# A change to a kernel

A Trainium2 kernel in raw Bass. Each change is traced through the code before it is run; then its result is given, and at the end why.

## The inputs

The reference program's inputs, by name, type and shape:

~~~text
x: float32 [4096, 128]
adj: float32 [4096, 4096]
L0_gnn_W: float32 [128, 128]
L0_gnn_B: float32 [128]
L1_gnn_gat_W: float32 [3, 128, 128]
L1_gnn_gat_a: float32 [3, 256, 1]
L1_gnn_edge_Wih: float32 [384, 128]
L1_gnn_edge_Whh: float32 [384, 128]
L1_gnn_edge_bih: float32 [384]
L1_gnn_edge_bhh: float32 [384]
L1_gnn_node_Wih: float32 [384, 128]
L1_gnn_node_Whh: float32 [384, 128]
L1_gnn_node_bih: float32 [384]
L1_gnn_node_bhh: float32 [384]
~~~

## The kernel

This version passes the check below. Parts that the changes do not touch are left out, as marked.

~~~python
from contextlib import ExitStack
import concourse.bass as bass
from concourse import mybir
F32 = mybir.dt.float32
BF16 = mybir.dt.bfloat16
FP8 = mybir.dt.float8e4
U32 = mybir.dt.uint32
I32 = mybir.dt.int32
U8 = mybir.dt.uint8
ALU = mybir.AluOpType
ACT = mybir.ActivationFunctionType
AX = mybir.AxisListType.X
P = 128
# ... lines 14 to 17 left out
CAND = 8 * SEG
SLOTS = 16
CHUNKS = 5
# ... lines 21 to 23 left out
RKEY, RROW, RSLOT, RVAL = 0, 1, 2, 3
REC = 4
RECS = REC * CHUNKS + 1
HEADS = 3
ROW = P + 3
HALF = P // 2
HALF_EDGES = EDGES // 2
WINDOWS = 6
EPS = 1e-5
BIG = 9e15
FP8_ONE = 56
class Chain:
    def __init__(self, eng, sem):
        self.eng, self.sem, self.n = eng, sem, 0
# ... lines 38 to 40 left out
    def mark(self, ins):
        self.n += 1
        ins.then_inc(self.sem, 1)
    def wait(self):
        self.eng.wait_ge(self.sem, self.n)
    def link(self, ins):
        self.mark(ins)
        self.wait()
# ... lines 49 to 74 left out
def spread(ap, axis, shape):
    return ap.unsqueeze(axis).broadcast_to(shape)
# ... lines 77 to 83 left out
        def sb(name, shape, dt, ctx=root):
            return ctx.enter_context(nc.sbuf_tensor(name, shape, dt))
        def ps(name, shape, dt, ctx=root):
            return ctx.enter_context(nc.psum_tensor(name, shape, dt))
        def sem(name, ctx):
            return root.enter_context(nc.semaphore(name))
# ... lines 90 to 99 left out
        m["before"] = sb("before", [P, P], F32)
        m["own"] = sb("own", [P, 1], F32)
        m["first"] = sb("first", [P, 1], F32)
# ... lines 103 to 176 left out
        dve.tensor_scalar(m["first"][:, :], m["own"][:, :], float(HALF), float(HALF_EDGES), ALU.is_ge, ALU.mult)\
# ... lines 178 to 181 left out
def extract(nc, ctx, sb, ps, sem, m, x_d, adj_d):
# ... lines 183 to 185 left out
    S = sb("S", [P, 2, CHUNKS + 1, P], F32, ctx)
# ... lines 187 to 221 left out
    s_dist = sem("s_dist", ctx)
# ... lines 223 to 257 left out
    def _(pool):
# ... lines 259 to 266 left out
        def step(t, b, h):
            if not early(t, 2):
# ... lines 269 to 273 left out
                for c in range(CHUNKS):
                    at = RROW * CHUNKS + c
# ... lines 276 to 298 left out
    def _(dve):
        ch = Chain(dve, s_v)
        def step(t, b, h):
# ... lines 302 to 308 left out
            shape = [P, CHUNKS, CAND]
# ... lines 310 to 336 left out
            if scanned or packed:
                ch.wait()
# ... lines 339 to 341 left out
            if scanned:
# ... lines 343 to 345 left out
                ch.wait()
                dve.sem_inc(s_cnt, 1)
            if packed:
                ch.wait()
# ... lines 350 to 356 left out
            ch.wait()
# ... lines 358 to 364 left out
            if packed:
                ch.wait()
# ... lines 367 to 371 left out
                ch.mark(dve.tensor_scalar(pay[:, b, BASE:BASE + 1], psB[:, 0:1], m["first"][:, :], None, ALU.add))
# ... lines 373 to 375 left out
            ch.wait()
# ... lines 377 to 382 left out
            if packed:
                ch.wait()
# ... lines 385 to 388 left out
            ch.wait()
# ... lines 390 to 394 left out
            if scanned:
                dve.wait_ge(s_dist, t + 1)
                dve.sem_inc(s_gv, 1)
                dve.tensor_scalar(Q[:, :], Q[:, :], half[:, :], None, ALU.is_lt)
                ch.wait()
# ... lines 400 to 417 left out
    def _(act):
# ... lines 419 to 431 left out
        def keep(t, g):
# ... lines 433 to 436 left out
            act.activation(m["maskT"][:, 8 * g:8 * g + 8, bass.ds(t * P, P)],
                           psT[:, g % 2, :].rearrange("p (j i) -> p j i", i=P), ACT.Copy,
                           scale=float(FP8_ONE)).then_inc(s_mask, 1)
        def expo(t, b):
            act.wait_ge(s_q, t + 1)
            act.sem_inc(s_ga, 1)
            act.activation(e[:, b, :], q[:, b, :], ACT.Exp, scale=-2.0).then_inc(s_exp, 1)
        def keep_sum(t, b):
# ... lines 445 to 447 left out
            act.activation(m["yT"][:, t, :], psY[:, b, 0:P], ACT.Copy).then_inc(s_y, 1)
        def step(t, b, h):
# ... lines 450 to 457 left out
            if not over(t, NT):
                act.wait_ge(s_mid, t + 1)
                act.sem_inc(s_ga, 1)
                act.activation(Q[:, :], m["iota"][:, :], ACT.Abs, bias=middle[:, :]).then_inc(s_dist, 1)
# ... lines 462 to 464 left out
    def _(pe):
        def turn(t, b, h):
# ... lines 467 to 511 left out
def first_norm(nc, root, ctx, sb, ps, sem, m, d, table_d, padded_d):
    FOUR = 4
# ... lines 514 to 523 left out
    w["H"] = sb("H", [P, NT, P], F32, root)
    w["mv"] = sb("mv_all", [P, NT, 2], F32, root)
    w["rstd"] = sb("rstd", [P, NT], F32, root)
    m["power"] = sb("power", [P, FOUR], F32, root)
    s_var, s_sd, s_pow = sem("s_var", ctx), sem("s_sd", ctx), sem("s_pow", ctx)
# ... lines 529 to 539 left out
    H = w["H"]
# ... lines 541 to 543 left out
    st = sb("st", [P, FOUR, 6], F32, ctx)
    mv = sb("mv", [P, FOUR, 2], F32, ctx)
# ... lines 546 to 569 left out
    s_ch = sem("s_ch2", ctx)
# ... lines 571 to 589 left out
    def _(sp):
        sp.dma_start(w["W0"][:, :], d["L0_gnn_W"]).then_inc(s_w0, 16)
        sp.dma_start(B0[:, :], d["L0_gnn_B"].partition_broadcast(P)).then_inc(s_w0, 16)
        def load(g, b, h):
# ... lines 594 to 596 left out
            sp.dma_start(H[:, bass.ds(g * FOUR, FOUR), :], rows_of(d["x"], g)).then_inc(s_x[b], 16)
        all_groups(sp, load)
        def store(g, b, h):
            sp.wait_ge(s_h, g + 1)
            sp.sem_inc(s_gs, 1)
            sp.dma_start(rows_of(table_d, g), H[:, bass.ds(g * FOUR, FOUR), :]).then_inc(s_tab[b], 16)
# ... lines 603 to 608 left out
    def _(pool):
# ... lines 610 to 614 left out
        pool.memset(m["power"][:, :], -0.5).then_inc(s_pow, 1)
        pool.wait_ge(s_pow, 1)
        def power(g, b, h):
            pool.wait_ge(s_var, g + 1)
            pool.sem_inc(s_gp, 1)
            four = w["rstd"][:, bass.ds(g * FOUR, FOUR)]
            pool.tensor_tensor(four, four, m["power"][:, :], ALU.pow).then_inc(s_sd, 1)
# ... lines 622 to 628 left out
    def _(act):
        def fetch(g, b, h):
# ... lines 631 to 633 left out
            act.activation(yb[:, b, :, :], m["yT"][:, bass.ds(g * FOUR, FOUR), :], ACT.Copy).then_inc(s_yb, 1)
        all_groups(act, fetch)
        def copy(g, b, h):
            act.wait_ge(s_ht, g + 1)
            act.sem_inc(s_ga, 1)
            act.activation(hT[:, bass.ds(g * FOUR, FOUR), :], psM[:, b, :, :], ACT.Copy).then_inc(s_htc, 1)
        all_groups(act, copy)
    @block.tensor
    def _(pe):
# ... lines 643 to 666 left out
        def turn(g, b):
# ... lines 668 to 671 left out
            for j in range(FOUR):
                last = pe.transpose(psM[:, b, j, :], H[:, g * FOUR + j, :], m["ident"][:, :])
# ... lines 674 to 680 left out
        def step(g, b, h):
            turn(g, b)
# ... lines 683 to 689 left out
    def _(dve):
        ch = Chain(dve, s_ch)
# ... lines 692 to 696 left out
        def biased(g, b, h):
            dve.wait_ge(s_x[b], 16 * (h + 1))
            dve.sem_inc(s_gv, 1)
            for j in range(FOUR):
                row = H[:, g * FOUR + j, :]
# ... lines 702 to 704 left out
        def rows(g, b, h, last_one=False):
# ... lines 706 to 709 left out
            four = H[:, bass.ds(g * FOUR, FOUR), :]
# ... lines 711 to 713 left out
            ch.wait()
            dve.sem_inc(s_pre, 1)
            for j in range(FOUR):
                last = dve.bn_stats(st[:, j, :], w["H"][:, g * FOUR + j, :])
            ch.link(last)
            for j in range(FOUR):
                last = dve.bn_aggr(mv[:, j, :], st[:, j, :])
            ch.link(last)
            dve.tensor_copy(w["mv"][:, bass.ds(g * FOUR, FOUR), :], mv[:, :, :])
            dve.tensor_scalar(w["rstd"][:, bass.ds(g * FOUR, FOUR)], mv[:, :, 1], EPS, None, ALU.add)\
                .then_inc(s_var, 1)
# ... lines 725 to 730 left out
        bias = Chain(dve, s_bc)
        dve.wait_ge(s_bl, 16 * len(bias_loads))
        dve.tensor_tensor(bsum[:, :], bi[:, :], bh[:, :], ALU.add)
        bias.link(dve.tensor_tensor(bi[:, :], bi[:, :], bh[:, :], ALU.add))
        for j in range(3):
            bias.link(dve.tensor_copy(parts[:, j, :], bi[:, :]))
            if j < 2:
                bias.link(dve.tensor_tensor(bi[:, :], bi[:, :], parts[:, j, :], ALU.subtract))
# ... lines 739 to 743 left out
        def normalise(g, b, h):
            for j in range(FOUR):
                t = g * FOUR + j
                last = dve.tensor_scalar(w["H"][:, t, :], w["H"][:, t, :], w["mv"][:, t, 0:1],
# ... lines 748 to 750 left out
        for i, (_, key, j) in enumerate(names):
# ... lines 752 to 756 left out
        bias.link(dve.tensor_scalar(w["bias8"][:, :, :], columns, 0.5, None, ALU.mult))
        dve.tensor_copy(w["bias8"][:, :, 2:3], columns[:, :, 2:3])
    return w
def edge_tables(sb, ctx):
    e = {}
    e["idx"] = sb("idx_all", [P, NT, CHUNKS], U32, ctx)
    e["row"] = sb("row_all", [P, NT, WINDOWS], F32, ctx)
# ... lines 764 to 768 left out
def logits(nc, ctx, sb, ps, sem, m, w, e, table_d):
    M9 = 3 * HEADS
    W = 512
    GROUPS, WIDE = 4, 32
# ... lines 773 to 798 left out
    def _(dve):
        ch = Chain(dve, s_c3)
# ... lines 801 to 808 left out
        def record(at):
            return m["rec_all"][:, :, at * CHUNKS:(at + 1) * CHUNKS]
# ... lines 811 to 813 left out
        dve.tensor_scalar(e["row"][:, :, 3:6], record(RROW)[:, :, 2:5], -float(HALF), None, ALU.add)
        dve.tensor_tensor(e["slot"][:, :, :, :], spread(spread(m["iota"][:, 1:SLOTS + 1], 1, [P, CHUNKS, SLOTS]),
                                                        1, [P, NT, CHUNKS, SLOTS]),
                          spread(record(RSLOT), 3, [P, NT, CHUNKS, SLOTS]), ALU.is_equal)
        ch.wait()
        dve.scalar_tensor_tensor(e["idx"][:, :, :], none[:, :, :], -1.0, record(RKEY), ALU.add, ALU.add)
        dve.scalar_tensor_tensor(e["mid"][:, :], e["half"][:, :], 0.5, m["ends"][:, :], ALU.add, ALU.subtract)
        ch.link(dve.tensor_tensor(e["nb"][:, :, :], spread(m["halves"][:, :], 1, [P, NT, SLOTS]),
                                  spread(e["half"][:, :], 2, [P, NT, SLOTS]), ALU.is_lt))
# ... lines 823 to 829 left out
    def _(pe):
# ... lines 831 to 838 left out
        for r in range(ROUNDS):
            for j in range(NT):
                for q in range(GROUPS):
                    at = (r * GROUPS + q) * W
                    last = pe.matmul(psU[q * WIDE:(q + 1) * WIDE, r, :], parts[:, j, :],
                                     m["maskT"][:, j, at:at + W].bitcast(FP8),
# ... lines 845 to 850 left out
    def _(act):
        for r in range(ROUNDS):
            act.wait_ge(s_u, r + 1)
            act.activation(U[:, r, :], psU[:, r, :], ACT.Copy).then_inc(s_uc, 1)
# ... lines 855 to 863 left out
def carve(region):
    at = [0]
    def place(*shape, dt=F32):
        n = 4
        for x in shape:
            n *= x
        ap = region[:, at[0]:at[0] + n].bitcast(dt)
        at[0] += n
        assert at[0] <= region.shape[1]
        if len(shape) == 2:
            return ap.rearrange("p (a b) -> p a b", b=shape[1])
        if len(shape) == 3:
            return ap.rearrange("p (a b c) -> p a b c", b=shape[1], c=shape[2])
        if len(shape) == 4:
            return ap.rearrange("p (a b c e) -> p a b c e", b=shape[1], c=shape[2], e=shape[3])
        return ap
    return place
class Gru:
    def __init__(self, tag, ctx, place, ps, sem, m, w, hb, supT, s_h, s_supc):
        self.m, self.w, self.hb, self.supT = m, w, hb, supT
        self.s_h, self.s_supc = s_h, s_supc
# ... lines 885 to 893 left out
        self.st = place(6)
        self.mv = place(bufs, 2)
# ... lines 896 to 902 left out
        self.s_nsc = sem("s_nsc" + tag, ctx)
# ... lines 904 to 908 left out
        self.s_var = sem("s_var3" + tag, ctx)
        self.s_root = sem("s_root" + tag, ctx)
        self.s_out = sem("s_rows" + tag, ctx)
    def turn_h(self, pe, t, b, landed):
        pe.wait_ge(self.s_h[b], landed)
        if not (isinstance(t, int) and t < 1):
            pe.wait_ge(self.s_nsc, t)
        pe.sem_inc(self.s_gt, 1)
        pe.transpose(self.psH, self.hb[:, b, :], self.m["ident"][:, :]).then_inc(self.s_ht, 1)
    def copy_h(self, act, t, b):
        act.wait_ge(self.s_ht, t + 1)
        act.sem_inc(self.s_ga, 1)
        act.activation(self.hT[:, b, :], self.psH, ACT.Copy).then_inc(self.s_htc, 1)
    def support(self, pe, t, b):
        pe.wait_ge(self.s_supc, t + 1)
        pe.wait_ge(self.s_htc, t + 1)
        pe.sem_inc(self.s_gt, 1)
        for k in range(HEADS):
            last = pe.matmul(self.psN, self.w["gatW"][:, k, :], self.supT[:, b, k + 1, :],
                             start=(k == 0), stop=(k == HEADS - 1))
        last.then_inc(self.s_ns, 1)
    def copy_support(self, act, t, b):
        act.wait_ge(self.s_ns, t + 1)
        act.sem_inc(self.s_ga, 1)
        act.activation(self.nsT[:, b, :], self.psN, ACT.Copy, scale=1.0 / HEADS).then_inc(self.s_nsc, 1)
# ... lines 934 to 944 left out
    def from_supports(self, pe, t, b):
        pe.wait_ge(self.s_nsc, t + 1)
# ... lines 947 to 951 left out
    def tanh_rz(self, act, t, b):
        act.wait_ge(self.s_gru, t + 1)
        act.sem_inc(self.s_ga, 1)
        act.activation(self.g1[:, b, :, :], self.psG[:, b, :, 0:2 * P], ACT.Tanh, scale=0.5).then_inc(self.s_g1, 1)
# ... lines 956 to 959 left out
    def n_input(self, dve, ch, t, b, part):
# ... lines 961 to 966 left out
        elif part == 1:
            ch.wait()
            dve.scalar_tensor_tensor(nn[:, :, :], nn[:, :, :], 0.5, psG[:, :, 2 * P:3 * P],
                                     ALU.mult, ALU.add).then_inc(self.s_nn, 1)
    def blend(self, dve, ch, t, b, landed, part):
        m, w, hb = self.m, self.w, self.hb
        g1, nt, df, oo, st, mv = self.g1[:, b], self.nt[:, b], self.df, self.oo, self.st, self.mv[:, b, :]
        if part == 0:
# ... lines 975 to 977 left out
            ch.mark(dve.tensor_tensor(df[:, :, :], spread(hb[:, b, :], 1, [P, 2, P]), nt[:, :, :], ALU.subtract))
            return
        ch.wait()
        if part == 1:
            ch.mark(dve.scalar_tensor_tensor(df[:, :, :], g1[:, :, P:2 * P], 1.0, df[:, :, :], ALU.add, ALU.mult))
        elif part == 2:
            ch.mark(dve.scalar_tensor_tensor(df[:, :, :], df[:, :, :], 0.5, nt[:, :, :], ALU.mult, ALU.add))
        elif part == 3:
            ch.mark(dve.tensor_tensor(oo[:, :], df[:, 0, :], df[:, 1, :], ALU.add))
        elif part == 4:
            ch.mark(dve.scalar_tensor_tensor(w["H"][:, t, :], oo[:, :], m["rec_all"][:, t, RECS - 1:RECS],
                                             hb[:, b, :], ALU.mult, ALU.add))
        elif part == 5:
            dve.sem_inc(self.s_res, 1)
            ch.mark(dve.bn_stats(st[:, :], w["H"][:, t, :]))
        elif part == 6:
            ch.mark(dve.bn_aggr(mv, st[:, :]))
        elif part == 7:
            dve.tensor_scalar(self.root[:, b, :], mv[:, 1:2], EPS, None, ALU.add).then_inc(self.s_var, 1)
    def power(self, pool, t, b):
        pool.wait_ge(self.s_var, t + 1)
        pool.sem_inc(self.s_gp, 1)
        pool.tensor_tensor(self.root[:, b, :], self.root[:, b, :], self.m["power"][:, 0:1], ALU.pow)\
            .then_inc(self.s_root, 1)
    def normalise(self, dve, t, b):
        dve.wait_ge(self.s_root, t + 1)
        dve.sem_inc(self.s_gv, 1)
        dve.tensor_scalar(self.w["H"][:, t, :], self.w["H"][:, t, :], self.mv[:, b, 0:1], self.root[:, b, :],
                          ALU.subtract, ALU.mult).then_inc(self.s_out, 1)
def attention(nc, ctx, sb, ps, sem, m, w, e, padded_d, out):
    place = carve(m["maskT"][:, :, :].rearrange("p a b -> p (a b)"))
    K4 = HEADS + 1
    C = CHUNKS
    GB = 8
# ... lines 1012 to 1023 stand in the diff
    Q = [place(EDGES // 2).bitcast(BF16) for _ in range(3)]
    EO = place(2, C, HEADS * SLOTS)
    L = place(2, HEADS, SLOTS)
# ... lines 1027 to 1033 left out
    pe3 = place(2, C * HEADS)
    vr = place(2, C * HEADS)
    coef = place(2, C * HEADS)
    supT = place(3, K4, WIDE)
# ... lines 1038 to 1041 left out
    nn = place(2, WIDE)
    nt = place(2, WIDE)
    df = place(2, WIDE)
    both = place(WIDE)
# ... lines 1046 to 1054 stand in the diff
    psM = ps("psM3", [P, 512], F32, ctx)
    psN = ps("psN3", [P, WIDE], F32, ctx)
    psR = ps("psR3", [P, WIDE], F32, ctx)
    psZ = ps("psZ3", [P, WIDE], F32, ctx)
    psI = ps("psI3", [P, WIDE], F32, ctx)
# ... lines 1060 to 1068 stand in the diff
     s_o, s_tr, s_fin, s_var, s_root, s_shift, s_rows) = (sem(n + "4", ctx) for n in names)
    block = ctx.enter_context(nc.Block())
    def value(t, c):
        return m["rec_all"][:, t, RVAL * C + c:RVAL * C + c + 1]
    def chunk_of(v):
        return v if v < SIDE else v - 1
    def landed(t):
        return 16 * C * (t // GB + 1)
    def nth(k, j):
        return 2 * k + j + 1
    def h_of(k):
        a, n = batches[k]
        return hT[:, a:a + n, :].rearrange("p t i -> p (t i)")
    def width(k):
        return batches[k][1] * P
    @block.sync
    def _(sp):
        for k, (a, n) in enumerate(batches):
            sp.wait_ge(s_rows, k + 1)
            sp.dma_start(out[a * P:(a + n) * P, :].rearrange("(t p) c -> p t c", p=P),
                         H[:, a:a + n, :]).then_inc(s_stored, 16)
# ... lines 1090 to 1096 stand in the diff
                pool.wait_ge(s_le, t - GB + 1)
            for c in range(C):
                pool.indirect_dma_start(G[:, t % GB, c, :], None, padded_d[:, :],
                                        bass.IndirectOffsetOnAxis(ap=e["idx"][:, t, c:c + 1], axis=0))\
                    .then_inc(s_gath[t % GB], 16)
# ... lines 1102 to 1113 stand in the diff
        ch = Chain(dve, s_ch)
        by_head = [P, HEADS, SLOTS]
        def one_hot(t):
# ... lines 1117 to 1122 stand in the diff
            dve.wait_ge(s_gath[t % GB], landed(t))
            if t >= 2:
                dve.wait_ge(s_l, t - 1)
            shape = [P, C, HEADS, SLOTS]
            dve.tensor_tensor(EO[:, t % 2, :, :].rearrange("p c (k s) -> p c k s", s=SLOTS),
                              spread(e["slot"][:, t, :, :], 2, shape),
                              spread(G[:, t % GB, :, P:ROW], 3, shape), ALU.mult).then_inc(s_eo, 1)
        def near_edges(t):
            dve.wait_ge(s_dist, t + 1)
            dve.tensor_scalar(Q[t % 3][:, :], Q[t % 3][:, :], e["half"][:, t:t + 1], None, ALU.is_lt)\
                .then_inc(s_near, 1)
        def softmax(t, part):
            b = t % 2
            if part == 0:
                dve.wait_ge(s_l, t + 1)
                ch.mark(dve.tensor_tensor(L[:, b, :, :],
                                          psL[:, 0:HEADS * SLOTS].rearrange("p (k s) -> p k s", s=SLOTS),
                                          spread(e["nb"][:, t, :], 1, by_head), ALU.add))
            elif part == 1:
                ch.wait()
                ch.mark(dve.tensor_reduce(mrd[:, b, 0:HEADS], L[:, b, :, :], AX, ALU.max))
            elif part == 2:
                ch.wait()
                dve.tensor_tensor(L[:, b, :, :], L[:, b, :, :], spread(mrd[:, b, 0:HEADS], 2, by_head),
                                  ALU.subtract).then_inc(s_lgt, 1)
            elif part == 3:
                dve.wait_ge(s_p, t + 1)
                ch.mark(dve.tensor_reduce(den[:, b, :], E[:, b, :, :], AX, ALU.add))
            elif part == 4:
                ch.wait()
                ch.mark(dve.reciprocal(mrd[:, b, HEADS:2 * HEADS], den[:, b, :]))
        def split(t, part):
            b = t % 2
            ch.wait()
# ... lines 1157 to 1160 left out
            elif part == 1:
                ch.mark(dve.tensor_tensor(rest[:, b, :], mrd[:, b, :], parts[b][:, 0, :], ALU.subtract))
            elif part == 2:
                ch.mark(dve.tensor_copy(parts[b][:, 1, :], rest[:, b, :]))
            elif part == 3:
                dve.tensor_tensor(parts[b][:, 2, :], rest[:, b, :], parts[b][:, 1, :], ALU.subtract)\
                    .then_inc(s_pn, 1)
        def edges_of(x, b):
            return x[:, b, :].rearrange("p (c k) -> p c k", k=HEADS)
        def coefficients(t, part):
# ... lines 1171 to 1176 left out
            elif part == 1:
                dve.wait_ge(s_mr, t + 1)
                dve.tensor_tensor(edges_of(le, b), G[:, t % GB, :, P:ROW], me[:, :, 0:HEADS], ALU.subtract)\
                    .then_inc(s_le, 1)
            elif part == 2:
                ch.mark(dve.tensor_tensor(edges_of(vr, b), me[:, :, HEADS:2 * HEADS],
                                          spread(m["rec_all"][:, t, RVAL * C:(RVAL + 1) * C], 2, [P, C, HEADS]),
# ... lines 1184 to 1202 stand in the diff
            if part == 0:
                dve.wait_ge(s_gr, nth(k, j))
                dve.wait_ge(s_hnb, nth(k, j))
                if k:
                    dve.wait_ge(s_nt, nth(k - 1, j))
                dve.scalar_tensor_tensor(nn[:, j, 0:n], gr[:, j, 0:n], 1.0, hn[:, j, 0:n], ALU.add, ALU.mult)\
                    .then_inc(s_na, 1)
            else:
                dve.wait_ge(s_na, nth(k, j))
                dve.wait_ge(s_in, nth(k, j))
                dve.tensor_tensor(nn[:, j, 0:n], nn[:, j, 0:n], psI[:, 0:n], ALU.add).then_inc(s_nn, 1)
        def blend(k, j, part):
            n = width(k)
            if part == 0:
                dve.wait_ge(s_nt, nth(k, j))
                ch.mark(dve.tensor_tensor(df[:, j, 0:n], h_of(k), nt[:, j, 0:n], ALU.subtract))
            else:
                dve.wait_ge(s_gz, nth(k, j))
                ch.wait()
                dve.scalar_tensor_tensor(df[:, j, 0:n], gz[:, j, 0:n], 1.0, df[:, j, 0:n], ALU.add, ALU.mult)\
                    .then_inc(s_ee, 1)
        def collect(k, part):
# ... lines 1225 to 1227 left out
            elif part == 1:
                dve.wait_ge(s_ee, nth(k, 1))
                ch.mark(dve.tensor_tensor(both[:, 0:n], df[:, 0, 0:n], df[:, 1, 0:n], ALU.add))
            else:
                if k:
                    dve.wait_ge(s_tr, k)
                ch.wait()
                dve.scalar_tensor_tensor(oT[:, 0:n], both[:, 0:n], 0.5, total[:, 0:n], ALU.mult, ALU.add)\
                    .then_inc(s_o, 1)
        def rows_of(k, i, part):
            a, n = batches[k]
            h = H[:, a + i, :]
# ... lines 1240 to 1242 left out
                                                ALU.mult, ALU.add)
                ch.mark(last)
            elif part == 1:
                ch.wait()
# ... lines 1247 to 1289 stand in the diff
                    yield
                    collect(k, 0)
                    yield
                    collect(k, 1)
# ... lines 1294 to 1305 stand in the diff
            if now:
                softmax(t, 0)
            next(work, None)
            if now:
# ... lines 1310 to 1343 left out
        for t in range(LAST + 1):
            step(t)
    @block.scalar
    def _(act):
        def distances(t):
            if t >= 3:
                act.wait_ge(s_me, t - 2)
            act.activation(Q[t % 3][:, :], m["iota"][:, :], ACT.Abs, bias=e["mid"][:, t:t + 1]).then_inc(s_dist, 1)
        def node_sum(t):
            act.wait_ge(s_hot, t + 1)
            if t >= 2:
                act.wait_ge(s_sup, t - 1)
            for v in range(WINDOWS):
# ... lines 1357 to 1368 stand in the diff
            return w["bias8"][:, j, g:g + 1]
        def keep_support(k):
# ... lines 1371 to 1377 stand in the diff
            act.wait_ge(s_r, nth(k, j))
            if k:
                act.wait_ge(s_na, nth(k - 1, j))
            act.activation(gr[:, j, 0:n], psR[:, 0:n], ACT.Tanh, bias=bias(j, 0), scale=0.5).then_inc(s_gr, 1)
        def from_state(k, j):
            n = width(k)
            act.wait_ge(s_hn, nth(k, j))
            if k:
                act.wait_ge(s_na, nth(k - 1, j))
            act.activation(hn[:, j, 0:n], psH[:, 0:n], ACT.Identity, bias=bias(j, 3), scale=0.5).then_inc(s_hnb, 1)
        def update_gate(k, j):
            n = width(k)
            act.wait_ge(s_z, nth(k, j))
            if k:
                act.wait_ge(s_ee, nth(k - 1, j))
            act.activation(gz[:, j, 0:n], psZ[:, 0:n], ACT.Tanh, bias=bias(j, 1), scale=0.5).then_inc(s_gz, 1)
        def new_state(k, j):
            n = width(k)
            act.wait_ge(s_nn, nth(k, j))
            if k:
                act.wait_ge(s_o, k)
            act.activation(nt[:, j, 0:n], nn[:, j, 0:n], ACT.Tanh, bias=bias(j, 2)).then_inc(s_nt, 1)
        def normalise(k):
# ... lines 1401 to 1408 stand in the diff
                act.wait_ge(s_lgt, t + 1)
                act.activation(E[:, t % 2, :, :], L[:, t % 2, :, :], ACT.Exp).then_inc(s_p, 1)
            if 2 <= t < NT + 2:
                keep_sums(t - 2)
            if 1 <= t <= NT:
                b = (t - 1) % 2
# ... lines 1415 to 1441 stand in the diff
        def row_logits(t):
            pe.wait_ge(s_eo, t + 1)
            pe.wait_ge(s_hot, t + 1)
            if t >= 1:
                pe.wait_ge(s_lgt, t)
            for v in range(WINDOWS):
                side = v // SIDE
                last = pe.matmul(psL[side * HALF:(side + 1) * HALF, 0:HEADS * SLOTS], R[:, t % 4, v, :],
                                 EO[:, t % 2, chunk_of(v), :], start=(v % SIDE == 0), stop=(v % SIDE == SIDE - 1))
            last.then_inc(s_l, 1)
# ... lines 1452 to 1457 stand in the diff
            for v in range(WINDOWS):
                side = v // SIDE
                last = pe.matmul(psS[:, side * wide:(side + 1) * wide], G[:, t % GB, chunk_of(v), 0:P],
                                 S[:, t % 2, v, :], start=(v % SIDE == 0), stop=(v % SIDE == SIDE - 1))
            last.then_inc(s_sup, 1)
        def to_edges(t):
            pe.wait_ge(s_pn, t + 1)
            pe.wait_ge(s_near, t + 1)
# ... lines 1466 to 1472 left out
        def gate(psum, k, j, g, of_h, of_x, done):
            n = width(k)
            x = nsT[:, 0:n] if j else supT[:, k % 3, 0, 0:n]
            if of_h:
                last = pe.matmul(psum[:, 0:n], w["hh"][:, j, g * P:(g + 1) * P], h_of(k), start=True, stop=not of_x)
# ... lines 1478 to 1488 stand in the diff
            last.then_inc(s_ns, 1)
        def reset_gate(k, j):
            if nth(k, j) > 1:
                pe.wait_ge(s_gr, nth(k, j) - 1)
            if j:
                pe.wait_ge(s_nsc, k + 1)
            gate(psR, k, j, 0, True, True, s_r)
        def update_gate(k, j):
            if nth(k, j) > 1:
                pe.wait_ge(s_gz, nth(k, j) - 1)
            gate(psZ, k, j, 1, True, True, s_z)
        def from_state(k, j):
            if nth(k, j) > 1:
                pe.wait_ge(s_hnb, nth(k, j) - 1)
            gate(psH, k, j, 2, True, False, s_hn)
        def from_input(k, j):
            if nth(k, j) > 1:
                pe.wait_ge(s_nn, nth(k, j) - 1)
# ... lines 1507 to 1516 stand in the diff
        def step(t):
            if t < NT:
                row_logits(t)
            if 1 <= t <= NT:
# ... lines 1521 to 1542 stand in the diff
    step(0)
    with eng.Fori(1, NT) as t:
        step(t)
class DenseSum:
# ... lines 1547 to 1552 left out
    def turn(self, pe, src, n, multiply):
        for c in range(NT // 4):
            for j in range(4):
                at = (4 * c + j) * P
                last = pe.transpose(self.psT[:, j, :], src[:, at:at + P], self.m["ident"][:, :])
# ... lines 1558 to 1563 left out
    def copy(self, act, n):
        for c in range(NT // 4):
            act.wait_ge(self.s_turned, n * (NT // 4) + c + 1)
            act.sem_inc(self.s_ga, 1)
            act.activation(self.T[:, :, :], self.psT[:, :, :], ACT.Copy).then_inc(self.s_copied, 1)
def weights_dense(nc, ctx, sb, ps, sem, m, x_d, adj_d):
    place = carve(m["maskT"][:, :, :].rearrange("p a b -> p (a b)"))
    A, B, X = place(N), place(N), place(NT, P)
    s_x, s_a, s_q, s_e, s_wt, s_sum, s_y, s_ch = (
# ... lines 1573 to 1589 left out
    def _(dve):
        ch = Chain(dve, s_ch)
# ... lines 1592 to 1607 left out
    def _(act):
        def step(t):
            act.wait_ge(s_q, t + 1)
            act.sem_inc(s_ga, 1)
            act.activation(B[:, :], B[:, :], ACT.Exp, scale=-2.0).then_inc(s_e, 1)
# ... lines 1613 to 1615 left out
            act.activation(m["yT"][:, t, :], psY[:, 0:P], ACT.Copy).then_inc(s_y, 1)
        tile_by_tile(act, step)
    @block.tensor
    def _(pe):
        pe.wait_ge(s_x, 16)
        def step(t):
# ... lines 1622 to 1625 left out
            ds.turn(pe, A, t, lambda j, block_t, first, last: pe.matmul(
                psY[:, 0:P], X[:, j, :], block_t, start=first, stop=last)).then_inc(s_sum, 1)
        tile_by_tile(pe, step)
def logits_dense(nc, ctx, sb, ps, sem, m, w, adj_d, logit_d):
    place = carve(m["maskT"][:, :, :].rearrange("p a b -> p (a b)"))
# ... lines 1631 to 1634 left out
    s_a, s_m, s_u, s_e6, s_t, s_tc, s_out, s_ch = (
# ... lines 1636 to 1653 left out
    def _(dve):
        ch = Chain(dve, s_ch)
# ... lines 1656 to 1671 left out
    def _(act):
        def step(t):
# ... lines 1674 to 1677 left out
            act.activation(rows[0:K2, bass.ds(t * P, P)], psR[0:K2, 0:P], ACT.Copy).then_inc(s_tc, 1)
        tile_by_tile(act, step)
    @block.tensor
    def _(pe):
        def step(t):
            pe.wait_ge(s_m, t + 1)
            pe.sem_inc(s_gt, 1)
            for n, mask in ((0, Mp), (1, Mm)):
                last = ds.turn(pe, mask, 2 * t + n, lambda j, block_t, first, last, n=n: pe.matmul(
                    psU[:, n, 0:K2], block_t, w["V"][:, j, :], start=first, stop=last))
# ... lines 1688 to 1694 left out
def attention_dense(nc, ctx, sb, ps, sem, m, w, adj_d, table_d, logit_d, out):
    place = carve(m["maskT"][:, :, :].rearrange("p a b -> p (a b)"))
    K4 = HEADS + 1
# ... lines 1698 to 1700 left out
    place = carve(m["yT"][:, :, :].rearrange("p a b -> p (a b)").bitcast(U8))
    hb = place(1, P)
    supT = place(1, K4, P)
    mx, den = place(1), place(1)
    psS = ps("psS_d", [P, K4, P], F32, ctx)
    s_all, s_h0, s_a, s_el, s_m, s_lk, s_lg, s_ex, s_s, s_sum, s_supc, s_stored, s_ch = (
        sem(n + "_ad", ctx) for n in ("all", "h0", "a", "el", "m", "lk", "lg", "ex", "s", "sum", "supc", "st", "ch"))
    s_gv, s_gp, s_ga, s_gt, s_gs = m["gates"]
    ds = DenseSum("ad", ctx, place, ps, sem, m, s_ga, s_gt)
    gru = Gru("d", ctx, place, ps, sem, m, w, hb, supT, [s_h0], s_supc)
    block = ctx.enter_context(nc.Block())
    @block.sync
    def _(sp):
# ... lines 1714 to 1728 left out
        sp.dma_start(out.rearrange("(t p) c -> p t c", p=P), w["H"][:, :, :]).then_inc(s_stored, 16)
        sp.wait_ge(s_stored, 16)
    @block.gpsimd
    def _(pool):
        tile_by_tile(pool, lambda t: gru.power(pool, t, 0))
    @block.vector
    def _(dve):
        ch = Chain(dve, s_ch)
        def step(t):
# ... lines 1738 to 1745 left out
            for k in range(HEADS):
                if k:
                    dve.wait_ge(s_sum, K4 * t + k + 1)
# ... lines 1749 to 1769 left out
    def _(act):
        def step(t):
            gru.copy_h(act, t, 0)
            ds.copy(act, K4 * t)
            for k in range(HEADS):
# ... lines 1775 to 1777 left out
                ds.copy(act, K4 * t + k + 1)
            act.wait_ge(s_sum, K4 * (t + 1))
            act.sem_inc(s_ga, 1)
            act.activation(supT[:, 0, :, :], psS[:, :, :], ACT.Copy).then_inc(s_supc, 1)
# ... lines 1782 to 1786 left out
    def _(pe):
        pe.wait_ge(s_all, 16)
        def step(t):
            gru.turn_h(pe, t, 0, 16 * (t + 1))
            for k in range(K4):
# ... lines 1792 to 1796 left out
                ds.turn(pe, L if k else A, K4 * t + k, lambda j, block_t, first, last, k=k: pe.matmul(
                    psS[:, k, :], hall[:, j, :], block_t, start=first, stop=last)).then_inc(s_sum, 1)
            gru.support(pe, t, 0)
# ... lines 1800 to 1805 left out
def kernel(**inputs):
# ... lines 1807 to 1811 left out
    for name in NAMES:
        a = _np.ascontiguousarray(inputs[name])
        arrays[f"in_{name}"] = a
        tensors[name] = nc.dram_tensor(f"in_{name}", a.shape, mybir.dt.from_np(a.dtype), kind="ExternalInput").ap()
# ... lines 1816 to 1819 left out
~~~

## The check

Each version is built for the chip and then run in the instruction-level simulator with its race detector on. The run must end, and the outputs must be finite and agree with the reference within bounds. A version can fail by a data race, a semaphore race, a deadlock, NaN or inf, wrong values, a read of memory that it has not written, or a refusal by the build. The simulator fills memory that was never written with NaN and refuses most reads of bytes that still belong to an earlier tile.

## Change 1, to the kernel above

~~~diff
--- before.py
+++ after.py
@@ -1012,12 +1012,21 @@
     SIDE = WINDOWS // 2
     BATCH = 4
     WIDE = BATCH * P
-    batches = [(4 * k, 4) for k in range(7)] + [(28, 2), (30, 2)]
-    begin = [4 * k + 6 for k in range(9)]
-    LAST = begin[-1] + 10
+    batches = [(4 * k, 4) for k in range(6)] + [(24, 2), (26, 2), (28, 2), (30, 1), (31, 1)]
+    begin = [4 * k + 5 for k in range(6)] + [29, 31, 33, 34, 35]
     batch_of = {a + i: k for k, (a, n) in enumerate(batches) for i in range(n)}
-    def stages(t, *offsets):
-        return [(k, o) for o in offsets for k in range(len(batches)) if begin[k] + o == t]
+    SPREAD = dict(sums=0, reset0=1, reset1=2, update1=3, turn=6, act0=0, act1=1, act2=2, act3=3, act4=4,
+                  new0=2, blend0=3, new1=4, blend1=5, rows0=6, rows2=7, power=12, shift=14)
+    PAIR = dict(sums=0, reset0=0, reset1=1, update1=1, turn=3, act0=0, act1=0, act2=1, act3=1, act4=2,
+                new0=1, blend0=2, new1=2, blend1=3, rows0=3, rows2=3, power=4, shift=5)
+    SHORT = dict(sums=0, reset0=0, reset1=0, update1=0, turn=2, act0=0, act1=0, act2=0, act3=0, act4=1,
+                 new0=0, blend0=1, new1=1, blend1=1, rows0=2, rows2=2, power=3, shift=3)
+    rhythm = [SPREAD] * 4 + [dict(SPREAD, power=9, shift=11), dict(SPREAD, power=7, shift=8)] + [PAIR] * 2 + [SHORT] * 3
+    LAST = max(begin[k] + rhythm[k]["shift"] for k in range(len(batches)))
+    def stages(t, *names):
+        return [(k, name) for k in range(len(batches)) for name in names if begin[k] + rhythm[k][name] == t]
+    uses = sorted((begin[k] + rhythm[k][name], k, name) for k in range(len(batches)) for name in ("sums", "turn"))
+    psN_free = {(k, name): uses[i - 1][1:] for i, (_, k, name) in enumerate(uses) if i}
     G = place(GB, C, ROW)
     R = place(4, WINDOWS, HALF)
     S = place(2, WINDOWS, K4 * HALF)
@@ -1046,9 +1055,9 @@
     total = place(WIDE)
     oT = place(WIDE)
     st = place(BATCH, 6)
-    mv = place(2, 2 * BATCH).rearrange("p b (t y) -> p b t y", y=2)
-    rt = place(2, BATCH)
-    shift = place(2, BATCH)
+    mv = place(4, 2 * BATCH).rearrange("p b (t y) -> p b t y", y=2)
+    rt = place(4, BATCH)
+    shift = place(4, BATCH)
     H, hT = w["H"], m["yT"]
     psS = ps("psS", [P, 2 * K4 * HALF], F32, ctx)
     psL = ps("psL3", [P, 512], F32, ctx)
@@ -1060,9 +1069,9 @@
     psH = ps("psH3", [P, WIDE], F32, ctx)
     s_gath = [sem(f"s_gath3{q}", ctx) for q in range(GB)]
     names = ("s_hot", "s_eo", "s_l", "s_lgt", "s_p", "s_pn", "s_me", "s_mr", "s_le", "s_pe", "s_cf", "s_s0", "s_sup",
-             "s_supc", "s_dist", "s_near", "s_stored", "s_ch4")
+             "s_supc", "s_dist", "s_near", "s_stored", "s_ch4", "s_s3", "s_cc")
     (s_hot, s_eo, s_l, s_lgt, s_p, s_pn, s_me, s_mr, s_le, s_pe, s_cf, s_s0, s_sup,
-     s_supc, s_dist, s_near, s_stored, s_ch) = (sem(n + "3", ctx) for n in names)
+     s_supc, s_dist, s_near, s_stored, s_ch, s_s3, s_cc) = (sem(n + "3", ctx) for n in names)
     names = ("s_ns", "s_nsc", "s_r", "s_z", "s_in", "s_hn", "s_gr", "s_gz", "s_hnb", "s_na", "s_nn", "s_nt", "s_ee",
              "s_o", "s_tr", "s_fin", "s_var", "s_root", "s_shift", "s_rows")
     (s_ns, s_nsc, s_r, s_z, s_in, s_hn, s_gr, s_gz, s_hnb, s_na, s_nn, s_nt, s_ee,
@@ -1090,7 +1099,6 @@
         sp.wait_ge(s_stored, 16 * len(batches))
     @block.gpsimd
     def _(pool):
-        AHEAD = 6
         def gather(t):
             if t >= GB:
                 pool.wait_ge(s_sup, t - GB + 1)
@@ -1102,12 +1110,12 @@
         def power(k):
             n = batches[k][1]
             pool.wait_ge(s_var, k + 1)
-            pool.tensor_tensor(rt[:, k % 2, 0:n], rt[:, k % 2, 0:n], m["power"][:, 0:n], ALU.pow)\
+            pool.tensor_tensor(rt[:, k % 4, 0:n], rt[:, k % 4, 0:n], m["power"][:, 0:n], ALU.pow)\
                 .then_inc(s_root, 1)
-        for t in range(LAST + AHEAD):
+        for t in range(LAST + 1):
             if t < NT:
                 gather(t)
-            for k, _ in stages(t - AHEAD, 8):
+            for k, _ in stages(t, "power"):
                 power(k)
     @block.vector
     def _(dve):
@@ -1117,6 +1125,7 @@
             if t >= 4:
                 dve.wait_ge(s_l, t - 3)
                 dve.wait_ge(s_s0, t - 3)
+                dve.wait_ge(s_s3, t - 3)
             dve.tensor_tensor(R[:, t % 4, :, :], spread(m["iota"][:, 0:HALF], 1, [P, WINDOWS, HALF]),
                               spread(e["row"][:, t, :], 2, [P, WINDOWS, HALF]), ALU.is_equal).then_inc(s_hot, 1)
         def edge_logits(t):
@@ -1184,19 +1193,22 @@
                                           ALU.mult))
             elif part == 3:
                 dve.wait_ge(s_pe, t + 1)
+                if t >= 2:
+                    dve.wait_ge(s_s3, t - 1)
                 ch.wait()
-                ch.mark(dve.tensor_tensor(coef[:, b, :], pe3[:, b, :], vr[:, b, :], ALU.mult))
+                dve.tensor_tensor(coef[:, b, :], pe3[:, b, :], vr[:, b, :], ALU.mult).then_inc(s_cc, 1)
             elif part == 4:
                 if t >= 2:
                     dve.wait_ge(s_sup, t - 1)
-                ch.wait()
-                shape = [P, SIDE, HEADS, HALF]
+                dve.wait_ge(s_cc, t + 1)
+                shape = [P, SIDE, HEADS - 1, HALF]
                 for side in range(2):
                     first = side * SIDE
                     last = dve.tensor_tensor(
-                        S[:, b, first:first + SIDE, HALF:K4 * HALF].rearrange("p v (k i) -> p v k i", i=HALF),
+                        S[:, b, first:first + SIDE, HALF:HEADS * HALF].rearrange("p v (k i) -> p v k i", i=HALF),
                         spread(R[:, t % 4, first:first + SIDE, :], 2, shape),
-                        spread(edges_of(coef, b)[:, chunk_of(first):chunk_of(first) + SIDE, :], 3, shape), ALU.mult)
+                        spread(edges_of(coef, b)[:, chunk_of(first):chunk_of(first) + SIDE, 0:HEADS - 1], 3, shape),
+                        ALU.mult)
                 last.then_inc(s_cf, 1)
         def candidate(k, j, part):
             n = width(k)
@@ -1247,43 +1259,43 @@
                 ch.mark(dve.bn_stats(st[:, i, :], h))
             else:
                 ch.wait()
-                ch.mark(dve.bn_aggr(mv[:, k % 2, i, :], st[:, i, :]))
+                ch.mark(dve.bn_aggr(mv[:, k % 4, i, :], st[:, i, :]))
         def pair(k, first):
             a, n = batches[k]
             here = range(first, min(first + 2, n))
             for part in range(3):
                 for i in here:
                     rows_of(k, i, part)
-            if first + 2 >= n and here:
+            if first + 2 >= n:
                 ch.wait()
-                dve.tensor_scalar(rt[:, k % 2, 0:n], mv[:, k % 2, 0:n, 1], EPS, None, ALU.add).then_inc(s_var, 1)
+                if k >= 4:
+                    dve.wait_ge(s_rows, k - 3)
+                dve.tensor_scalar(rt[:, k % 4, 0:n], mv[:, k % 4, 0:n, 1], EPS, None, ALU.add).then_inc(s_var, 1)
         def shifts(k):
             n = batches[k][1]
             dve.wait_ge(s_root, k + 1)
-            if k >= 2:
-                dve.wait_ge(s_rows, k - 1)
-            dve.scalar_tensor_tensor(shift[:, k % 2, 0:n], mv[:, k % 2, 0:n, 0], -1.0, rt[:, k % 2, 0:n],
+            if k >= 4:
+                dve.wait_ge(s_rows, k - 3)
+            dve.scalar_tensor_tensor(shift[:, k % 4, 0:n], mv[:, k % 4, 0:n, 0], -1.0, rt[:, k % 4, 0:n],
                                      ALU.mult, ALU.mult).then_inc(s_shift, 1)
         def gru(t):
-            for k, o in stages(t, 10, 2, 3, 4, 5, 6, 7):
-                if o == 10:
-                    shifts(k)
-                elif o == 2:
+            for k, stage in stages(t, "new0", "new1", "blend0", "blend1", "rows0", "rows2", "shift"):
+                if stage == "new0":
                     candidate(k, 0, 0)
                     yield
                     candidate(k, 0, 1)
                     yield
-                elif o == 3:
+                elif stage == "new1":
                     candidate(k, 1, 0)
                     yield
-                elif o == 4:
                     candidate(k, 1, 1)
                     yield
+                elif stage == "blend0":
                     blend(k, 0, 0)
                     yield
                     blend(k, 0, 1)
                     yield
-                elif o == 5:
+                elif stage == "blend1":
                     blend(k, 1, 0)
                     yield
                     blend(k, 1, 1)
@@ -1294,12 +1306,15 @@
                     yield
                     collect(k, 2)
                     yield
-                elif o == 6:
+                elif stage == "rows0":
                     pair(k, 0)
                     yield
-                elif o == 7:
-                    pair(k, 2)
-                    yield
+                elif stage == "rows2":
+                    if batches[k][1] > 2:
+                        pair(k, 2)
+                        yield
+                else:
+                    shifts(k)
         def step(t):
             now, after, second = t < NT, t < NT - 1, 1 <= t <= NT
             work = gru(t)
@@ -1357,12 +1372,21 @@
                 last = act.activation(S[:, t % 2, v, 0:HALF], R[:, t % 4, v, :], ACT.Copy,
                                       scale=value(t, chunk_of(v)))
             last.then_inc(s_s0, 1)
+        def last_head(t):
+            act.wait_ge(s_cc, t + 1)
+            if t >= 2:
+                act.wait_ge(s_sup, t - 1)
+            for v in range(WINDOWS):
+                at = chunk_of(v) * HEADS + HEADS - 1
+                last = act.activation(S[:, t % 2, v, HEADS * HALF:K4 * HALF], R[:, t % 4, v, :], ACT.Copy,
+                                      scale=coef[:, t % 2, at:at + 1])
+            last.then_inc(s_s3, 1)
         def keep_sums(t):
             k = batch_of[t]
             at = (t - batches[k][0]) * P
             act.wait_ge(s_sup, t + 1)
             if k >= 3:
-                act.wait_ge(s_z, nth(k - 3, 1))
+                act.wait_ge(s_in, nth(k - 3, 1))
             act.activation(supT[:, k % 3, :, at:at + P].rearrange("p k (s i) -> p s k i", i=HALF),
                            psS[:, :].rearrange("p (s k i) -> p s k i", k=K4, i=HALF), ACT.Copy).then_inc(s_supc, 1)
         def bias(j, g):
@@ -1371,7 +1395,7 @@
             n = width(k)
             act.wait_ge(s_ns, k + 1)
             if k:
-                act.wait_ge(s_z, nth(k - 1, 1))
+                act.wait_ge(s_in, nth(k - 1, 1))
             act.activation(nsT[:, 0:n], psN[:, 0:n], ACT.Copy, scale=1.0 / HEADS).then_inc(s_nsc, 1)
         def reset_gate(k, j):
             n = width(k)
@@ -1401,8 +1425,8 @@
             a, n = batches[k]
             act.wait_ge(s_shift, k + 1)
             for i in range(n):
-                last = act.activation(H[:, a + i, :], H[:, a + i, :], ACT.Identity, bias=shift[:, k % 2, i:i + 1],
-                                      scale=rt[:, k % 2, i:i + 1])
+                last = act.activation(H[:, a + i, :], H[:, a + i, :], ACT.Identity, bias=shift[:, k % 4, i:i + 1],
+                                      scale=rt[:, k % 4, i:i + 1])
             last.then_inc(s_rows, 1)
         def step(t):
             if t < NT:
@@ -1415,27 +1439,28 @@
                 act.wait_ge(s_le, t)
                 act.activation(pe3[:, b, :], le[:, b, :], ACT.Exp).then_inc(s_pe, 1)
                 node_sum(t - 1)
+                last_head(t - 1)
             if t < NT - 1:
                 distances(t + 1)
-            for k, o in stages(t, 11, 0, 1, 2, 3, 4):
-                if o == 11:
+            for k, stage in stages(t, "act0", "act1", "act2", "act3", "act4", "shift"):
+                if stage == "act0":
+                    from_state(k, 0)
+                    keep_support(k)
+                elif stage == "act1":
+                    reset_gate(k, 0)
+                elif stage == "act2":
+                    update_gate(k, 0)
+                    reset_gate(k, 1)
+                    new_state(k, 0)
+                elif stage == "act3":
+                    from_state(k, 1)
+                    update_gate(k, 1)
+                elif stage == "act4":
+                    new_state(k, 1)
+                else:
                     normalise(k)
-                elif o == 0:
-                    keep_support(k)
-                    reset_gate(k, 0)
-                elif o == 1:
-                    from_state(k, 0)
-                    update_gate(k, 0)
-                elif o == 2:
-                    reset_gate(k, 1)
-                    from_state(k, 1)
-                    new_state(k, 0)
-                elif o == 3:
-                    update_gate(k, 1)
-                elif o == 4:
-                    new_state(k, 1)
         distances(0)
-        for t in range(LAST + 2):
+        for t in range(LAST + 1):
             step(t)
     @block.tensor
     def _(pe):
@@ -1452,6 +1477,7 @@
         def weighted_sums(t):
             pe.wait_ge(s_cf, t + 1)
             pe.wait_ge(s_s0, t + 1)
+            pe.wait_ge(s_s3, t + 1)
             if t >= 1:
                 pe.wait_ge(s_supc, t)
             wide = K4 * HALF
@@ -1478,11 +1504,14 @@
             if of_x:
                 last = pe.matmul(psum[:, 0:n], w["ih"][:, j, g * P:(g + 1) * P], x, start=not of_h, stop=True)
             last.then_inc(done, 1)
+        def psN_is_read(k, name):
+            if (k, name) in psN_free:
+                of, what = psN_free[k, name]
+                pe.wait_ge(s_nsc if what == "sums" else s_var, of + 1)
         def support(k):
             n = width(k)
             pe.wait_ge(s_supc, batches[k][0] + batches[k][1])
-            if k >= 2:
-                pe.wait_ge(s_var, k - 1)
+            psN_is_read(k, "sums")
             for i in range(HEADS):
                 last = pe.matmul(psN[:, 0:n], w["gatW"][:, i, :], supT[:, k % 3, i + 1, 0:n],
                                  start=(i == 0), stop=(i == HEADS - 1))
@@ -1507,10 +1536,7 @@
             gate(psI, k, j, 2, False, True, s_in)
         def turn_rows(k):
             pe.wait_ge(s_o, k + 1)
-            if k + 1 < len(batches):
-                pe.wait_ge(s_nsc, k + 2)
-            else:
-                pe.wait_ge(s_var, k)
+            psN_is_read(k, "turn")
             for i in range(batches[k][1]):
                 last = pe.transpose(psN[:, i * P:(i + 1) * P], oT[:, i * P:(i + 1) * P], m["ident"][:, :])
             last.then_inc(s_tr, 1)
@@ -1521,22 +1547,22 @@
                 to_edges(t - 1)
             if 2 <= t < NT + 2:
                 weighted_sums(t - 2)
-            for k, o in stages(t, 6, 0, 1, 2, 3):
-                if o == 6:
+            for k, stage in stages(t, "sums", "reset0", "reset1", "update1", "turn"):
+                if stage == "sums":
+                    from_state(k, 0)
+                    support(k)
+                elif stage == "reset0":
+                    reset_gate(k, 0)
+                    from_input(k, 0)
+                elif stage == "reset1":
+                    update_gate(k, 0)
+                    reset_gate(k, 1)
+                elif stage == "update1":
+                    from_state(k, 1)
+                    update_gate(k, 1)
+                    from_input(k, 1)
+                else:
                     turn_rows(k)
-                elif o == 0:
-                    support(k)
-                    reset_gate(k, 0)
-                elif o == 1:
-                    from_state(k, 0)
-                    from_input(k, 0)
-                    update_gate(k, 0)
-                elif o == 2:
-                    reset_gate(k, 1)
-                    from_state(k, 1)
-                else:
-                    from_input(k, 1)
-                    update_gate(k, 1)
         for t in range(LAST + 1):
             step(t)
 def tile_by_tile(eng, step):
~~~

### Trace

1. The diff, in order.
   - Batches: nine become eleven. New stage tables `SPREAD`, `PAIR`, `SHORT`, `rhythm`, plus `stages` by name and `psN_free`.
   - `mv`, `rt`, `shift` go from 2 to 4 slots. New semaphores `s_s3`, `s_cc`.
   - Pool: `AHEAD` is gone and power runs at its stage.
   - DVE: `one_hot` gains `s_s3`. `coefficients` parts 3 and 4 use `s_cc`, and S gets only two heads. `pair` and `shifts` use k % 4 with `s_rows`. `gru` is reordered.
   - ACT: new `last_head`, `s_in` instead of `s_z` in two waits, stages reordered.
   - PE: `weighted_sums` waits on `s_s3`, `psN_is_read` replaces fixed waits, stages reordered.

2. Tables. `begin` = 5, 9, 13, 17, 21, 25, 29, 31, 33, 34, 35; `rhythm` has 4+2+2+3 = 11 entries. Shifts fall at 19, 23, 27, 31, 32, 33, 34, 36, 36, 37, 38, so LAST = 38 and every loop reaches it. Powers fall at 17, 21, 25, 29, 30, 32, 33, 35, 36, 37, 38. Both are monotone, so the counters `s_root`, `s_shift`, `s_rows` count batches in order.

3. Space. mv grows 64 bytes, rt and shift 32 each: 128 bytes in a `carve` region. Two semaphores are added; the kernel's full count is in omitted lines.

4. S bytes. DVE writes `HALF:HEADS * HALF` = 64:192, two heads of 64. ACT writes 192:256 with scale column `chunk_of(v) * HEADS + 2`; `node_sum` writes 0:64. All 256 columns are covered without overlap. The slice `0:HEADS - 1` spread to [P,3,2,64] matches. R holds 0 or 1, so the values are unchanged, and a per-partition scale is legal for ACTIVATE.

5. Is `coef` ordered? Part 3 waits for `s_s3 >= t-1`, i.e. `last_head(t-2)`, before rewriting slot t%2, then increments `s_cc`. Part 4 and `last_head` wait for `s_cc >= t+1`. The Trainium skill says a same-engine DVE read-after-write needs a semaphore; this one supplies it in place of the chain mark. R reuse is held by `s_s3 >= t-3`. S reuse is held by `s_sup >= t-1`, and PE waits for `s_s3 >= t+1`. These hand-offs are complete.

6. Does `last_head(t-1)` in ACT step t close a cycle? It blocks ACT's later stages until DVE `coefficients(t-1, 3)` in step t. DVE gru work ahead of that must therefore not need ACT stages of step t. SPREAD: new0=2 needs act0/act1 = 0/1; blend0=3 needs act2=2; new1=4 needs act3=3; blend1=5 needs act4=4. PAIR: 1 against 0, 2 against 1, 3 against 2. SHORT shares steps, but only from t=33, beyond `second` (t <= 32). The placement of `near_edges` is left out; `distances(t+1)` follows `last_head` in step t, so `near_edges(t)` is served by step t-1.

7. psN. Uses sorted: s0@5, s1@9, t0@11, s2@13, t1@15 ... s6@29, t5@31, s7@31, t6@32, s8@33, t7@34, s9@34, t8@35, s10@35, t9@36, t10@37. PE iterates k outermost, so within step 31 t5 precedes s7, and in 34 t7 precedes s9: the same order as the sort. Each use waits for its predecessor's reader, `s_nsc` or `s_var`, and earlier ones follow by PE order.

8. Step 31 is suspicious: `support(7)` waits for `s_var >= 6`, which comes from `pair(5, 2)` in DVE step 32, yet DVE step 32 also needs `to_edges(31)` from PE step 32. After `work = gru(t)`, step's first actions are `if now: softmax(t, 0)` and `next(work, None)`. At t=32 `now` is false, and the first `next` runs `shifts(4)` then all of `pair(5, 2)` before its yield. `shifts(4)` needs power(4) (Pool 30) and s_rows 1; `pair(5,2)` needs s_tr 6 (PE 31, before support(7)) and s_rows 2. DVE step 31 needs PE's step-31 edge work, which precedes the stages, s_tr 6 from `turn_rows(5)`, which PE issues before support(7), and batch-6 data from PE 30. The wait is satisfied before any coefficient part.

9. Step 32: `pair(6, 0)` needs `turn_rows(6)`, which needs s_nsc 8 from ACT 31 (`keep_support(7)`, fed by support(7)) and s_o 7 from `collect(6, 2)` earlier in DVE 32. `candidate(7,0,0)` needs s_gr 15 and s_hnb 15, both ACT 31. No ACT stage of 32 is required.

10. Step 33. PE `from_input(8,0)` needs s_nn 16, from `candidate(7,1,1)`, which follows shifts(5) and `candidate(7,1,0)` on DVE. ACT `new_state(8,0)` waits for `s_o >= 8`, from DVE step 34. DVE reaches it: candidate(8,0) needs s_gr 17 and s_hnb 17, issued earlier by ACT; blend(7,1) needs s_nt 16, `new_state(7,1)`, ordered before batch 8 on ACT; collect(7,2) needs s_tr 7. PE's `from_input(8,1)` needs s_nn 17, DVE 33. No loop forms.

11. Step 34. support(9) needs s_var 8 from DVE's batch-7 rows; those need t7, issued before it. Batch 8 then does new1, blend0, blend1, using s_gr 18 and s_hnb 18 (ACT 33) and s_nt 18 (ACT 34, before batch 9). `new_state(9,0)` needs s_o 9 from that collect. Step 35 repeats this: rows(8), then support(10) on s_var 9. At 37, t10 waits for s_var 10 from DVE 36. `pair(10,0)` needs s_rows 7, ACT 34.

12. Is `s_in` the last reader's mark? In update1 the order is from_state, update_gate, from_input, so nth(k,1) of s_in ends all reads of supT slot and nsT; the skill states matmuls complete in program order. keep_sums(12) at ACT 14 needs s_in 2 (PE 8); keep_sums(30) at 32 needs 14 (PE 30); keep_sums(31) at 33 needs 16 (PE 32).

13. mv has only DVE readers: shift(3)@31 before rows(7)@34, shift(6)@34 before rows(10)@37, and the `ch.wait()` before each `bn_aggr`, on a `bn_stats` issued after that read, covers it. One-tile batches pass `first + 2 >= n` once, so s_var rises once per batch.

14. Pool. power(4) at 30 waits for s_var 5 (DVE 28) before gather(31), needed around DVE 30 or 31. power(0) at 17 waits on DVE 12. Neither starves a gather.

15. Interleaved counters: new_state order is (7,1)@33, (8,0)@33, then (8,1)@34, (9,0)@34, batch-major; blends likewise, (7,1)@34 before (8,0)@34. nth() stays true.

16. Forecast: a pass. The riskiest new access is support(7) overwriting psN while rows of batch 5 are still being read; `psN_is_read` with `s_var >= 6` orders it, and the early `next(work, None)` keeps it from hanging. Residual risk lies in the omitted DVE placements and the semaphore total.

Verdict before the run: it passes the check (chance of passing: 82 in 100).

### Result

The version passed the check.

## Why change 1 passed

A near version deadlocked:

~~~text
DeadlockException: Deadlock detected!
simulate(): machine quiescent with 10 timeline(s) still parked — deadlock:
  Core 0: DVE waits for ACT, ACT waits for DVE.
  The program has branches, so an instruction said to be still to come may never run.
  Core 0: DVE is stuck at I-6149 (TensorTensor, kernel.py:1230): s_nt4 (Sem208) is 0 and must be >= 1. ACT I-7909 (Activation, kernel.py:1423) would add 1, but comes 18 instructions after I-7885, where ACT is stuck; 21 more instructions would add to it.
[cut]
~~~

From that version to this one:

~~~diff
--- before.py
+++ after.py
@@ -1014,13 +1014,13 @@
     WIDE = BATCH * P
     batches = [(4 * k, 4) for k in range(6)] + [(24, 2), (26, 2), (28, 2), (30, 1), (31, 1)]
-    begin = [4 * k + 5 for k in range(6)] + [28, 30, 32, 33, 34]
+    begin = [4 * k + 5 for k in range(6)] + [29, 31, 33, 34, 35]
     batch_of = {a + i: k for k, (a, n) in enumerate(batches) for i in range(n)}
     SPREAD = dict(sums=0, reset0=1, reset1=2, update1=3, turn=6, act0=0, act1=1, act2=2, act3=3, act4=4,
                   new0=2, blend0=3, new1=4, blend1=5, rows0=6, rows2=7, power=12, shift=14)
-    PAIR = dict(sums=0, reset0=0, reset1=1, update1=1, turn=4, act0=0, act1=0, act2=1, act3=1, act4=2,
-                new0=1, blend0=2, new1=2, blend1=3, rows0=4, rows2=4, power=5, shift=6)
+    PAIR = dict(sums=0, reset0=0, reset1=1, update1=1, turn=3, act0=0, act1=0, act2=1, act3=1, act4=2,
+                new0=1, blend0=2, new1=2, blend1=3, rows0=3, rows2=3, power=4, shift=5)
     SHORT = dict(sums=0, reset0=0, reset1=0, update1=0, turn=2, act0=0, act1=0, act2=0, act3=0, act4=1,
                  new0=0, blend0=1, new1=1, blend1=1, rows0=2, rows2=2, power=3, shift=3)
-    rhythm = [SPREAD] * 6 + [PAIR] * 2 + [SHORT] * 3
+    rhythm = [SPREAD] * 4 + [dict(SPREAD, power=9, shift=11), dict(SPREAD, power=7, shift=8)] + [PAIR] * 2 + [SHORT] * 3
     LAST = max(begin[k] + rhythm[k]["shift"] for k in range(len(batches)))
     def stages(t, *names):
@@ -1452,6 +1452,6 @@
                     update_gate(k, 0)
                     reset_gate(k, 1)
+                    new_state(k, 0)
                 elif stage == "act3":
-                    new_state(k, 0)
                     from_state(k, 1)
                     update_gate(k, 1)
~~~

The riskiest place is the hand-off from ACT to DVE within one step. DVE runs `softmax(t, 0)`, then `next(work, None)`. In step 8 that first `next` reaches `blend(0, 0, 0)`, which waits for `s_nt >= 1`. ACT opens step 8 with `act.wait_ge(s_lgt, t + 1)`, value 9, and `softmax(8, 2)` on DVE supplies it only after the blend. So `new_state(0, 0)` must be issued by ACT in step 7. Here it stands under "act2", offset 2, against `blend0=3`: 5 + 2 = 7 and 5 + 3 = 8.

The near version had it first under "act3", step 8. Its message shows DVE at a TensorTensor with s_nt4 at 0, and the ACT instruction that would add 1 still ahead of where ACT is stuck. The distance fits the `Exp` of `E` waiting on `s_lgt` (likely): then come one `keep_sums`, one `pe3` Exp, 6 + 6 window copies and one `distances`, so `new_state` is 16 on. Second waits in `node_sum` and `last_head`, if issued separately, make 18.

The rule comes from the code and the message: each engine issues in program order. The kernel before change 1 had `new_state(k, 0)` at `o == 2` and `blend(k, 0, 0)` at `o == 4`, which protected it.

On a chip. No chip run of this version is shown, and a pass in the simulator leaves that open.

The trace in hindsight. The forecast was right. Step 6 decided it: "blend0=3 needs act2=2" is the relation that the near version broke. It named only `last_head` as ACT's block; in the near run ACT likely stopped earlier, at the `s_lgt` wait. Step 16 instead ranked `support(7)` riskiest; no run shows that place failing. Step 6's placing of `coefficients(t-1, 3)` and `near_edges` rests on left-out DVE lines, as does the semaphore total in step 3; the pass settles both for the build and simulator only.

To carry over. When stages move in a software pipeline of in-order engines, check for each consumer that its producer is issued before any wait in the producer's step that needs later work of the consumer's same step, starting with the first batch.
